# A change to a kernel

A Trainium2 kernel in raw Bass. Each change is traced through the code before it is run; then its result is given, and at the end why.

## The kernel

This version passes the check below. Parts that the changes do not touch are left out, as marked.

~~~python
import concourse.bass as bass
from concourse import mybir
from concourse.alu_op_type import AluOpType as ALU
from contextlib import ExitStack
F32 = mybir.dt.float32
I32 = mybir.dt.int32
BF16 = mybir.dt.bfloat16
F16 = mybir.dt.float16
ACT = mybir.ActivationFunctionType
AX = mybir.AxisListType
DVE_ENGINE = [mybir.EngineType.DVE]
SP_ENGINE = [mybir.EngineType.SP]
P = 128
HEAD = 4
K = 4
GROUP = P * K
WINDOW = 128
SLOTS = 4
SG = 2
ST = SG * K
IG = SLOTS * SG
F = 32
HID = 64
H = 2
ROW = HID + H
PART = 7
BEFORE = 3
SROWS = 64
BIG = 1.0e38
EPS = 1e-5
SLOPE = 0.2
SCRATCH = 16432
CLAMPED = "set-up clamps the starts"
NOWHERE = 1 << 20
CLASSES = ((2, 64, 64), (3, 84, 42), (4, 64, 32), (5, 72, 24), (6, 63, 21), (7, 72, 18), (8, 80, 16), (9, 84, 14),
           (10, 96, 12), (11, 66, 11), (12, 50, 10), (13, 99, 9), (14, 18, 9), (14, 48, 8), (15, 64, 8))
FIRST_TILES = 912
HEAD_TILES = sum(tiles for _, tiles, _ in CLASSES)
WIDEST = max(span for span, _, _ in CLASSES)
ALL_HIGHS = 100
BANK = 512
# ... lines 42 to 47 stand in the diff
    tile = 0
    for span, tiles, per_block in CLASSES:
        yield span, slice(tile, tile + tiles), pieces_of(span)
        tile += tiles
def piece_range(pieces):
    own = [tiles for _, tiles, n in class_ranges() if n == pieces]
    return slice(own[0].start, own[-1].stop)
class Head:
    def __init__(self):
        self.blocks, self.units, self.items = [], [], []
        tile = 0
        for span, tiles, per_block in CLASSES:
            pieces = pieces_of(span)
            size = span * ALL_HIGHS // pieces
            for _ in range(tiles // per_block):
                block, first = len(self.blocks), len(self.units)
# ... lines 64 to 68 left out
                    self.items.append({"tiles": list(range(t, t + step)), "span": span, "first": len(self.units),
                                       "last": len(self.units) + len(banks) // 2 - 1})
# ... lines 71 to 80 left out
        self.read, self.blocks = read, head.blocks[:blocks]
# ... lines 82 to 106 left out
        self.steps = len(self.weight) + 8
# ... lines 108 to 112 left out
        whole, at, adds, n, done = sum(self.weight), {}, {}, 0, 0
# ... lines 114 to 125 left out
    rows = groups // K
# ... lines 127 to 132 left out
class Link:
    def __init__(self, engine, sem):
        self.engine, self.sem, self.count, self.base = engine, sem, 0, 0
    def __call__(self, instruction):
        instruction.then_inc(self.sem, 1)
        self.count += 1
        self.engine.wait_ge(self.sem, self.base + self.count)
    def iteration(self, i, per_iteration, before):
        self.base, self.count = i * per_iteration + before, 0
    def after(self, total):
        self.base, self.count = 0, total
def wide(ap, at, shape):
    return ap.unsqueeze(at).to_broadcast(shape)
def build(nc, x, src, dst, edge_attr, wl_in, bl_in, wr_in, wl_out, bl_out, wr_out,
          w1, b1, w2s, b2s, w2d, b2d, attn, out):
    N, E = x.shape[0], src.shape[0]
    IT, G, J, NCH = sizes(N, E)
    LONG = K * GROUP
    NK = NCH * K
    assert NK == ALL_HIGHS
    FULLJ, RESTJ = E // LONG, E % LONG
# ... lines 154 to 164 left out
    with ExitStack() as whole:
        def sb(name, shape, dt=F32, ctx=whole):
            return ctx.enter_context(nc.sbuf_tensor(name, shape, dt))
        by_slot = {stage: [whole.enter_context(nc.semaphore(f"{stage}_gathered{s}")) for s in range(SLOTS)]
# ... lines 169 to 172 left out
        def new_sem(ctx, name):
            sem = ctx.enter_context(nc.semaphore(name))
            spent.append(sem.num)
            return sem
# ... lines 177 to 182 left out
        ident = sb("ident", [P, P])
        iota = sb("iota", [P, WINDOW])
        unit_col = sb("unit_col", [P, 1])
        pid = sb("pid", [P, 1])
        ones = sb("ones", [1, P])
        attn_sb = sb("attn_sb", [P, HID])
        w_in_t = sb("w_in_t", [4 * F, HID])
# ... lines 190 to 192 left out
        w_out_t = sb("w_out_t", [HID, F])
        w_node = sb("w_node", [F + 1, 2 * ROW + F])
        w1_twice = sb("w1_twice", [HID, F])
        table_a = sb("table_a", [P, NCH * GROUP])
        scratch = sb("scratch", [P, SCRATCH])
        nodes = sb("nodes", [P, NCH, K, F])
        rest = sb("rest", [P, NCH, K, F])
        src_idx = sb("src_idx", [P, G + IG, K], I32)
        dst_rel = sb("dst_rel", [P, G + SG, K])
        e_tab = sb("e_tab", [P, BEFORE + G + SROWS, K, H])
        win = sb("win", [1, G], I32)
        head = Head()
        HB, T1 = len(head.blocks), HEAD_TILES
        JH = -(-T1 // 16)
        assert T1 % ST == 0 and NK * 5 <= 512
        HT = JH * 16
# ... lines 209 to 212 left out
        at = COUNTS
        head_key, at = scratch[:, at:at + HT], at + HT
        head_low, at = scratch[:, at:at + HT], at + HT
        count_up, at = scratch[:, at:at + WIDEST * NK // 2].bitcast(F16), at + WIDEST * NK // 2
        sums, at = scratch[:, at:at + 2 * F].rearrange("p (w f) -> p w f", w=2), at + 2 * F
        places, at = scratch[:, at:at + 2 * WINDOW].rearrange("p (w q) -> p w q", w=2), at + 2 * WINDOW
        lows, at = scratch[:, at:at + RING * P].bitcast(BF16).rearrange("p (i w q) -> p i w q", i=RING, w=2), at + RING * P
        assert at <= SCRATCH
        flat_rest = rest[:, :, :, :].rearrange("p c k f -> p (c k) f")
        general = sb("general", [1, 1], I32)
        attn_whole = sb("attn_whole", [P, HID])
        gath = sb("gath", [P, SLOTS, ST, ROW])
        idx_buf = sb("idx_buf", [P, SLOTS, ST], I32)
        onehot = sb("onehot", [P, 2, ST, WINDOW])
        flat_nodes = nodes[:, :, :, :].rearrange("p c k f -> p (c k) f")
        BIG_W = 2 * F + 2 * ROW
        w_big, add_big = (nodes[:, :, :, :].rearrange("p c k f -> p (c k f)")[:, i * BIG_W:(i + 1) * BIG_W]
                          for i in range(2))
        with ExitStack() as ctx:
# ... lines 232 to 238 stand in the diff
            win_f = sb("win_f", [1, G], F32, ctx)
# ... lines 240 to 256 stand in the diff
            ps_b = ctx.enter_context(nc.psum_tensor("ps_b", [P, 512], F32))
# ... lines 258 to 264 stand in the diff
                                  .rearrange("p (c q) -> p c q", q=P)
# ... lines 266 to 272 stand in the diff
            count_i = flat_rest[:, :, :].rearrange("p a f -> p (a f)")[:, 0:WIDEST * NK].bitcast(I32)
            head_win_f = sb("head_win_f", [1, HB], F32, ctx)
            within = sb("within", [P, len(CLASSES)], F32, ctx)
            column_i = sb("column_i", [P, HB], I32, ctx)
# ... lines 277 to 296 stand in the diff
            turned_used = new_sem(ctx, "turned_used")
            w_turned = new_sem(ctx, "w_turned")
            after_loaded, copies_stored, cols_made, bad_ready, bad_turned = (
                new_sem(ctx, n) for n in ("after_loaded", "copies_stored", "cols_made",
                                                             "bad_ready", "bad_turned"))
            win_ready = new_sem(ctx, "win_ready")
            win_spread = new_sem(ctx, "win_spread")
            block = ctx.enter_context(nc.Block())
            @block.gpsimd
            def _(pool):
                pool.iota(iota_i[:, :], [[1, P]], base=0, channel_multiplier=0).then_inc(iotas, 1)
# ... lines 308 to 335 stand in the diff
                             allow_slow_non_contiguous=True).then_inc(after_loaded, 16)
                sp.wait_ge(pads_set, 2)
                full = N // GROUP
                sp.dma_start(nodes[:, 0:full, :, :].rearrange("p c k f -> p c (k f)"),
                             x[0:full * GROUP, :].rearrange("(c p k) f -> p c (k f)", p=P, k=K)).then_inc(x_loaded, 16)
# ... lines 341 to 347 stand in the diff
                sp.wait_ge(around_set, 2)
                at = BEFORE * GROUP
                sp.dma_start(dst_dram[0:at].rearrange("(p q) -> p q", p=P), lead[:, :]).then_inc(copies_stored, 16)
                sp.dma_start(dst_dram[at:at + J * LONG].rearrange("(j q) -> j q", q=LONG), rows_i[0:J, :])\
                  .then_inc(copies_stored, 16)
                sp.dma_start(dst_dram[at + J * LONG:].rearrange("(p q) -> p q", p=P), trail[:, :])\
                  .then_inc(copies_stored, 16)
                sp.wait_ge(copies_stored, 80)
                sp.wait_ge(src_loaded, 48)
                sp.wait_ge(dst_loaded, 48)
                sp.wait_ge(after_loaded, 16)
# ... lines 359 to 364 stand in the diff
                act.dma_start(wr_back[:, :], wr_out).then_inc(w_loaded, 16)
# ... lines 366 to 372 stand in the diff
                act.dma_start(w_node[F:F + 1, 0:HID], b2s.rearrange("(a f) -> a f", a=1)).then_inc(w_loaded, 16)
                act.dma_start(w_node[F:F + 1, ROW:ROW + HID], b2d.rearrange("(a f) -> a f", a=1)).then_inc(w_loaded, 16)
# ... lines 375 to 423 stand in the diff
                                       ALU.logical_shift_left))
# ... lines 425 to 446 stand in the diff
                    blocks = tiles // per_block
                    starts = start_row[:, tile:tile + tiles]
                    dve.tensor_scalar(limit_row[:, tile:tile + tiles], starts, float(span), None, ALU.add)
                    placed = dve.tensor_scalar(head_win_f[:, b:b + blocks], starts[:, ::per_block], float(N), None,
                                               ALU.min)
                    tile, b = tile + tiles, b + blocks
                link(placed)
                tile, b = 0, 0
# ... lines 455 to 485 stand in the diff
                    blocks = tiles // per_block
                    columns = head_rel[0:per_block * span, b:b + blocks]
                    dve.scalar_tensor_tensor(columns, ps_w[0:per_block * span, 3, b:b + blocks],
                                             within[0:per_block * span, i:i + 1],
# ... lines 490 to 520 stand in the diff
                ends_of_parts = range(PART * IG, min(G, -(-E // GROUP) + 2), PART * IG)
                if ends_of_parts:
                    a, b = ends_of_parts[0], ends_of_parts[-1] + 1
# ... lines 524 to 569 stand in the diff
                b = 0
                for i, (span, tiles, per_block) in enumerate(CLASSES):
                    pe.matmul(ps_w[0:per_block * span, 3, b:b + tiles // per_block],
# ... lines 573 to 578 stand in the diff
                pe.wait_ge(w_loaded, 15 * 16)
                for part in range(4):
# ... lines 581 to 590 stand in the diff
            n0, slots = done // ST, IT * SLOTS - done // ST
            taken, adds = plan.tiles(slots)
            read = plan.read
            lent = sum(1 for step in range(QUARTERS * read) for i, t in taken.get(step, ()) if t == 0)
            def kept_before(b):
                return head.blocks[b]["end"] - plan.first_unit
            with ExitStack() as ctx:
                counts = scratch[:, 0:COUNTS].bitcast(BF16).rearrange("p (w a q) -> p w a q", w=2, a=NK)
# ... lines 599 to 602 left out
                ps_s = ctx.enter_context(nc.psum_tensor(f"{tag}_ps_s", [P, 512], F32))
                sem = lambda n: new_sem(ctx, f"{tag}_{n}")
# ... lines 605 to 611 left out
                opened, padded, cells_made, counted, kept, cut, less, multiplied, summed_up, windowed, \
                    head_added, onehot_ready, summed, tail_added, turned, placed, quarter_used, distant, lent_ready = map(sem, (
                        "opened", "padded", "cells_made", "counted", "kept", "cut", "less", "multiplied",
                        "summed_up", "windowed", "head_added", "onehot_ready", "summed", "tail_added", "turned", "placed",
                        "quarter_used", "distant", "lent_ready"))
                stored = [sem(f"stored{w}") for w in range(2)]
                loaded = [sem(f"loaded{q}") for q in range(2 * QUARTERS)]
# ... lines 619 to 625 stand in the diff
                        pool.sem_inc(opened, 1)
                        for t in range(ST):
                            g, k = (n0 + i) * SG + t // K, t % K
                            pool.indirect_dma_start(
                                out=gath[:, s, t, 0:F], out_offset=None, in_=table_dram,
                                in_offset=bass.IndirectOffsetOnAxis(ap=src_idx[:, g, k:k + 1], axis=0),
                            ).then_inc(gathered[s], 16)
                @block.sync
                def _(sp):
# ... lines 635 to 638 left out
                    for w in range(2 if store else 0):
                        sp.wait_ge(stored[w], (len(plan.blocks) + 1 - w) // 2 * 16)
# ... lines 641 to 651 left out
                def _(act):
                    for i in range(lent):
                        if i >= 2:
                            act.wait_ge(summed, i - 1)
                        for t in range(ST):
                            g, k = (n0 + i) * SG + t // K, t % K
                            far = act.activation(onehot[:, i % 2, t, :], iota[:, :], ACT.Square,
                                                 bias=dst_rel[:, g, k:k + 1], scale=-1.0)
                        far.then_inc(distant, 1)
                        act.wait_ge(distant, i + 1)
                        act.activation(onehot[:, i % 2, :, :], onehot[:, i % 2, :, :], ACT.Relu,
                                       bias=unit_col[:, 0:1], scale=-2.0).then_inc(lent_ready, 1)
                    if values is not None:
                        act.activation(parts[:, :, 0:F], values, ACT.Copy).then_inc(cut, 1)
                    for u, unit in enumerate(head.units[plan.first_unit:plan.end_unit]):
                        b, q, d = unit["block"], unit["size"], unit["span"]
                        if values is not None and u in (4, 8):
                            act.wait_ge(less, u // 4)
                            part = u // 4
                            act.activation(parts[:, :, part * F:(part + 1) * F], carry, ACT.Copy).then_inc(cut, 1)
                        c, odd = divmod(u - TURN, 2)
                        if values is not None and 0 <= c < NCH and not odd:
                            act.wait_ge(turned, c + 1)
                            act.activation(table_a[3 * F:4 * F, c * GROUP:(c + 1) * GROUP]
                                           .rearrange("f (p k) -> f k p", k=K),
                                           ps_s[3 * F:4 * F, :].rearrange("f (k p) -> f k p", k=K), ACT.Copy)\
                               .then_inc(placed, 1)
# ... lines 679 to 691 left out
                        act.activation(to, ps_c[u % 3][:, :, 0:q].rearrange("p h (d a) -> p h a d", d=d),
                                       ACT.Copy).then_inc(kept, 1)
                @block.tensor
                def _(pe):
                    for step in range(plan.steps):
# ... lines 697 to 710 left out
                        if values is not None and 0 <= c < NCH and not odd:
                            if c:
                                pe.wait_ge(placed, c)
# ... lines 714 to 716 left out
                            m.then_inc(turned, 1)
# ... lines 718 to 757 left out
                def _(dve):
                    def make_onehot(i):
                        if i >= 2:
                            dve.wait_ge(summed, i - 1)
                        dve.tensor_tensor(
                            onehot[:, i % 2, :, :], wide(iota[:, :], 1, [P, ST, WINDOW]),
                            wide(dst_rel[:, (n0 + i) * SG:(n0 + i + 1) * SG, :].rearrange("p g k -> p (g k)"), 2,
                                 [P, ST, WINDOW]), ALU.is_equal).then_inc(onehot_ready, 1)
# ... lines 766 to 769 left out
                        for i, tile in enumerate(item["tiles"]):
# ... lines 771 to 843 left out
        def general_sum(tag, rows, table, slots, fill, cleared):
            with ExitStack() as ctx:
                rel = sb(f"{tag}_rel", [P, ST], F32, ctx)
                ps = ctx.enter_context(nc.psum_tensor(f"{tag}_ps", [rows, WINDOW], F32))
# ... lines 848 to 1125 left out
        with ExitStack() as ctx:
# ... lines 1127 to 1139 left out
            SPAN = 5
# ... lines 1141 to 1235 left out
        with ExitStack() as ctx:
# ... lines 1237 to 1240 left out
            ps = [ctx.enter_context(nc.psum_tensor(f"ps_n{i}", [P, K, 256], F32)) for i in range(4)]
            sem = lambda n: new_sem(ctx, f"n1_{n}")
            (pads_set, rows_loaded, places_made, places_stored, projected, squared, var_ready, sqrt_done, rec_done,
             taken) = map(sem, ("pads_set", "rows_loaded", "places_made", "places_stored", "projected", "squared",
                                "var_ready", "sqrt_done", "rec_done", "taken"))
# ... lines 1246 to 1369 left out
            bias = sb("bias", [P, SLOTS, ST * H], F32, ctx)
# ... lines 1371 to 1381 left out
            ps_s = ctx.enter_context(nc.psum_tensor("ps_s", [P, K, P], F32))
# ... lines 1383 to 1848 left out
        with ExitStack() as ctx:
            SPAN = 5
# ... lines 1851 to 1855 left out
            ps = [ctx.enter_context(nc.psum_tensor(f"ps_out{g}", [P, 512], F32)) for g in range(8)]
# ... lines 1857 to 1933 left out
~~~

## The check

Each version is built for the chip and then run in the instruction-level simulator with its race detector on. The run must end, and the outputs must be finite and agree with the reference within bounds. A version can fail by a data race, a semaphore race, a deadlock, NaN or inf, wrong values, a read of memory that it has not written, or a refusal by the build. The simulator fills memory that was never written with NaN and refuses most reads of bytes that still belong to an earlier tile. The race detector takes semaphore waits and drains, with what follows from them, as order. Queue order serves between TensorE's matmuls and transposes, except in the row-tile case below; on another engine it does not order a compute instruction's write after an earlier compute instruction's read, whatever the distance. It also counts as data races, when nothing orders them, two engines on one PSUM bank and 32-partition quadrant, reads included; two matmuls from different row tiles of one tiling mode into one bank and quadrant; and two Pool instructions in which different Q7 cores both read or both write the same 16 partitions, the cores being counted from each operand's start partition. A wait on an engine's compute instruction covers its earlier compute instructions. Most reads of SBUF or PSUM bytes last written under another tensor's name are refused, padding included.

## Change 1, to the kernel above

~~~diff
--- before.py
+++ after.py
@@ -42,6 +42,7 @@
 RING = 4
 LEAD = 2
 QUARTERS = 4
+EARLY = SLOTS
 def pieces_of(span):
     return next(n for n in (1, 2, 4) if span * ALL_HIGHS // n <= BANK)
 def class_ranges():
@@ -232,7 +233,8 @@
             rows_i = scratch[:, 0:LONG].bitcast(I32)
             rows_f = scratch[:, LONG:3 * LONG].rearrange("p (w q) -> p w q", w=2)
             src_rows = onehot[:, :, :, :].rearrange("p a b c -> p (a b c)").bitcast(I32)
-            even = FULLJ // 16 * 16
+            even, last = FULLJ // 16 * 16, min(96, FULLJ // 32 * 32)
+            assert even <= last
             iota_i = sb("iota_i", [P, P], I32, ctx)
             pid_i = sb("pid_i", [P, 1], I32, ctx)
             dst_col = sb("dst_col", [P, G, K], F32, ctx)
@@ -240,17 +242,19 @@
             w_rows = sb("w_rows", [HID, 3, HID], F32, ctx)
             lead = sb("lead", [P, BEFORE * GROUP // P], I32, ctx)
             trail = sb("trail", [P, (SROWS + 1) * GROUP // P], I32, ctx)
-            linear = sb("linear", [F + 1, HID], F32, ctx)
+            linear = sb("linear", [F + 1, 2, HID], F32, ctx)
             around_set = new_sem(ctx, "around_set")
             after_i = sb("after_i", [P, 1], I32, ctx)
             after_f = sb("after_f", [P, 1], F32, ctx)
             mark = sb("mark", [1, 1], F32, ctx)
-            lowest = sb("lowest", [P, 1], F32, ctx)
-            bad = sb("bad", [P, 5], F32, ctx)
+            worst = sb("worst", [P, 1], F32, ctx)
+            bad = sb("bad", [P, 8], F32, ctx)
+            zero_col = sb("zero_col", [P, 1], F32, ctx)
+            beyond = sb("beyond", [P, 1], F32, ctx)
             steps = scratch[:, 3 * LONG:4 * LONG]
             steps_end = 4 * LONG
             assert 2 * HT >= G * K
-            reach = scratch[:, steps_end:steps_end + G * K]
+            seen = [scratch[:, at:at + G * K].rearrange("p (g k) -> p g k", k=K) for at in (steps_end, LONG)]
             bad_row = sb("bad_row", [1, P], F32, ctx)
             ps_t = ctx.enter_context(nc.psum_tensor("ps_t", [P, 16, P], F32))
             ps_w = ctx.enter_context(nc.psum_tensor("ps_w", [P, 4, 128], F32))
@@ -258,7 +262,8 @@
             ps_s = ctx.enter_context(nc.psum_tensor("ps_starts", [P, 2, 512], F32))
             CLASS_COLUMNS = len(CLASSES) * P
             assert CLASS_COLUMNS <= 2 * ST * WINDOW
-            start_row, limit_row = (sb(n, [1, HT], F32, ctx) for n in ("start_row", "limit_row"))
+            limit_row = sb("limit_row", [1, HT], F32, ctx)
+            start_row = e_tab[0:1, :, :, :].rearrange("p g k h -> p (g k h)")[:, CLASS_COLUMNS:CLASS_COLUMNS + HT]
             within_f = onehot[0:1, :, :, :].rearrange("p a b c -> p (a b c)")[:, 0:CLASS_COLUMNS]\
                 .rearrange("p (c q) -> p c q", q=P)
             within_i, spread_i = (table_a[0:rows, at:at + CLASS_COLUMNS].bitcast(I32)
@@ -266,7 +271,7 @@
                                   for rows, at in ((1, 0), (64, CLASS_COLUMNS)))
             assert steps_end + 3 * HT <= COUNTS
             low_i, high_i, dst_v = (scratch[:, steps_end + i * HT:steps_end + (i + 1) * HT] for i in range(3))
-            quarter = low_i
+            quarter, offset = low_i, high_i
             low_i, high_i = low_i.bitcast(I32), high_i.bitcast(I32)
             of_rest = flat_rest[:, :, :].rearrange("p a f -> p (a f)")
             src_v = of_rest[:, WIDEST * NK:WIDEST * NK + HT].bitcast(I32)
@@ -277,20 +282,23 @@
             column_f = sb("column_f", [P, HB], F32, ctx)
             spread_f = e_tab[0:64, :, :, :].rearrange("p g k h -> p (g k h)")[:, 0:CLASS_COLUMNS]\
                 .rearrange("p (c q) -> p c q", q=P)
-            within_made, columns_loaded, head_turned, head_used, starts_ready, starts_spread, limits_ready, \
+            within_made, columns_loaded, starts_ready, starts_spread, limits_ready, \
                 limits_spread, within_ready, head_placed, head_spread, limits_used = (
                     new_sem(ctx, n) for n in (
-                        "within_made", "columns_loaded", "head_turned", "head_used", "starts_ready", "starts_spread",
+                        "within_made", "columns_loaded", "starts_ready", "starts_spread",
                         "limits_ready", "limits_spread", "within_ready", "head_placed", "head_spread",
                         "limits_used"))
             pads_set = new_sem(ctx, "pads_set")
+            src_pads, dst_pads, zeroed, steps_made, rel_made, offset_made, checked = (
+                new_sem(ctx, n) for n in ("src_pads", "dst_pads", "zeroed", "steps_made", "rel_made", "offset_made",
+                                          "checked"))
+            full_groups, rest_rows = E // GROUP, E % GROUP // K
+            CHECKS = 4 + 2 * bool(rest_rows)
             src_loaded = new_sem(ctx, "src_loaded")
             dst_loaded = new_sem(ctx, "dst_loaded")
             x_loaded = new_sem(ctx, "x_loaded")
             w_loaded = new_sem(ctx, "w_loaded")
             iotas = new_sem(ctx, "iotas")
-            consts = new_sem(ctx, "consts")
-            src_used = new_sem(ctx, "src_used")
             link_sem = new_sem(ctx, "setup_link")
             rows_ready = new_sem(ctx, "rows_ready")
             turned = new_sem(ctx, "turned")
@@ -308,28 +316,35 @@
                 pool.iota(pid_i[:, :], [[0, 1]], base=0, channel_multiplier=1).then_inc(iotas, 1)
                 pool.memset(nodes[:, N // GROUP:NCH, :, :], 0.0).then_inc(pads_set, 1)
                 pool.memset(w_node[:, :], 0.0).then_inc(pads_set, 1)
+                pool.memset(column_i[:, :], 0).then_inc(pads_set, 1)
                 pool.memset(lead[:, :], -1).then_inc(around_set, 1)
                 pool.memset(trail[:, :], NOWHERE).then_inc(around_set, 1)
-                pool.memset(table_a[0:3 * F, 2 * CLASS_COLUMNS:], 0.0)
-                pool.memset(column_i[:, :], 0).then_inc(pads_set, 1)
+                pool.memset(within_i[:, :, :], 0).then_inc(within_made, 1)
                 pool.iota(count_i, [[1, WIDEST * NK]], base=0, channel_multiplier=0).then_inc(within_made, 1)
-                pool.memset(spread_i, 1).then_inc(within_made, 1)
-                pool.memset(within_i[:, :, :], 0).then_inc(within_made, 1)
                 pool.wait_ge(within_made, 3)
                 for i, (span, _, per_block) in enumerate(CLASSES):
                     pool.iota(spread_i[:, i, 0:per_block * span].rearrange("p (t d) -> p t d", d=span),
                               [[1, per_block], [0, span]], base=0, channel_multiplier=-1).then_inc(within_made, 1)
                     pool.iota(within_i[:, i, 0:per_block * span].rearrange("a (t d) -> a t d", d=span),
                               [[0, per_block], [1, span]], base=0, channel_multiplier=0).then_inc(within_made, 1)
-                pool.wait_ge(within_ready, 1)
-                pool.memset(table_a[0:3 * F, 0:2 * CLASS_COLUMNS], 0.0)
+                pool.wait_ge(turned_used, 2)
+                for i in range(EARLY):
+                    for t in range(ST):
+                        g, k = (FIRST_TILES // ST + i) * SG + t // K, t % K
+                        pool.indirect_dma_start(
+                            out=gath[:, i, t, 0:F], out_offset=None, in_=x,
+                            in_offset=bass.IndirectOffsetOnAxis(ap=src_idx[:, g, k:k + 1], axis=0),
+                        ).then_inc(by_slot["sum_x"][i], 16)
             @block.sync
             def _(sp):
-                sp.wait_ge(consts, 1)
-                for rows, values, landed in ((rows_i, dst, dst_loaded), (src_rows, src, src_loaded)):
-                    for lo, hi in ((0, even), (even, FULLJ)):
-                        sp.dma_start(rows[lo:hi, :], values[lo * LONG:hi * LONG].rearrange("(j q) -> j q", q=LONG))\
-                          .then_inc(landed, 16)
+                loads = ((src_rows, src, src_loaded, src_pads), (rows_i, dst, dst_loaded, dst_pads))
+                for rows, values, landed, _ in loads:
+                    sp.dma_start(rows[0:even, :], values[0:even * LONG].rearrange("(j q) -> j q", q=LONG))\
+                      .then_inc(landed, 16)
+                for rows, values, landed, pads in loads:
+                    sp.wait_ge(pads, 1)
+                    sp.dma_start(rows[even:FULLJ, :], values[even * LONG:FULLJ * LONG].rearrange("(j q) -> j q", q=LONG))\
+                      .then_inc(landed, 16)
                     sp.dma_start(rows[FULLJ:FULLJ + 1, 0:RESTJ],
                                  values[FULLJ * LONG:E].rearrange("(j q) -> j q", q=RESTJ)).then_inc(landed, 16)
                 sp.dma_start(after_i[0:FULLJ, :], dst[LONG:E:LONG].rearrange("(j a) -> j a", a=1),
@@ -341,7 +356,7 @@
                 left = (N - full * GROUP) // K
                 sp.dma_start(nodes[0:left, full, :, :].rearrange("p k f -> p (k f)"),
                              x[full * GROUP:N, :].rearrange("(p k) f -> p (k f)", k=K)).then_inc(x_loaded, 16)
-                sp.wait_ge(rows_ready, 1)
+                sp.wait_ge(rows_ready, 2)
                 sp.dma_start(drow_dram, rows_f[0:J, 1, :]).then_inc(copies_stored, 16)
                 sp.wait_ge(cols_made, 1)
                 sp.dma_start(dcol_dram, dst_col[:, :, :].rearrange("p g k -> p (g k)")).then_inc(copies_stored, 16)
@@ -359,6 +374,14 @@
                 sp.wait_ge(x_loaded, 32)
             @block.scalar
             def _(act):
+                tile, b = 0, 0
+                act.wait_ge(pads_set, 3)
+                for span, tiles, per_block in CLASSES:
+                    blocks = tiles // per_block
+                    act.dma_start(column_i[0:per_block, b:b + blocks],
+                                  dst[tile * P:(tile + tiles) * P:P].rearrange("(b t) -> t b", b=blocks),
+                                  allow_slow_non_contiguous=True).then_inc(columns_loaded, 16)
+                    tile, b = tile + tiles, b + blocks
                 act.dma_start(w_rows[0:HID, 0, 0:F], wl_in).then_inc(w_loaded, 16)
                 act.dma_start(w_rows[0:HID, 1, 0:F], wr_in).then_inc(w_loaded, 16)
                 act.dma_start(w_rows[0:F, 2, :], wl_out).then_inc(w_loaded, 16)
@@ -366,7 +389,6 @@
                 act.dma_start(b_in[:, :], bl_in.rearrange("(f a) -> f a", a=1)).then_inc(w_loaded, 16)
                 act.dma_start(b_out[3 * F:4 * F, :], bl_out.rearrange("(f a) -> f a", a=1)).then_inc(w_loaded, 16)
                 act.dma_start(attn_sb[:, :], attn.rearrange("a h f -> a (h f)").to_broadcast([P, HID])).then_inc(w_loaded, 16)
-                act.wait_ge(pads_set, 2)
                 act.dma_start(w_node[0:F, 0:HID], w2s).then_inc(w_loaded, 16)
                 act.dma_start(w_node[0:F, ROW:ROW + HID], w2d).then_inc(w_loaded, 16)
                 act.dma_start(w_node[0:F, 2 * ROW:2 * ROW + F], w1).then_inc(w_loaded, 16)
@@ -375,49 +397,74 @@
                 act.dma_start(w_node[F:F + 1, 2 * ROW:2 * ROW + F], b1.rearrange("(a f) -> a f", a=1)).then_inc(w_loaded, 16)
                 act.dma_start(w1_twice[0:F, :], w1).then_inc(w_loaded, 16)
                 act.dma_start(w1_twice[F:HID, :], w1).then_inc(w_loaded, 16)
-                tile, b = 0, 0
-                act.wait_ge(pads_set, 3)
-                for span, tiles, per_block in CLASSES:
-                    blocks = tiles // per_block
-                    act.dma_start(column_i[0:per_block, b:b + blocks],
-                                  dst[tile * P:(tile + tiles) * P:P].rearrange("(b t) -> t b", b=blocks),
-                                  allow_slow_non_contiguous=True).then_inc(columns_loaded, 16)
-                    tile, b = tile + tiles, b + blocks
+                act.wait_ge(rows_ready, 1)
+                nothing = zero_col[0:3 * F, 0:1]
+                act.activation(table_a[0:3 * F, 2 * CLASS_COLUMNS:],
+                               nothing.to_broadcast([3 * F, NCH * GROUP - 2 * CLASS_COLUMNS]), ACT.Copy)\
+                   .then_inc(zeroed, 1)
+                act.wait_ge(within_ready, 1)
+                act.activation(table_a[0:3 * F, 0:2 * CLASS_COLUMNS], nothing.to_broadcast([3 * F, 2 * CLASS_COLUMNS]),
+                               ACT.Copy).then_inc(zeroed, 1)
+                act.wait_ge(steps_made, 1)
+                act.activation(steps[0:J, :], steps[0:J, :], ACT.Relu, scale=-1.0, accum_out=bad[0:J, 0:1])\
+                   .then_inc(checked, 1)
+                act.wait_ge(rel_made, 1)
+                act.activation(seen[0][:, 0:full_groups, :], dst_rel[:, 0:full_groups, :], ACT.Relu, scale=-1.0,
+                               accum_out=bad[:, 1:2]).then_inc(checked, 1)
+                act.activation(seen[1][:, 0:full_groups, :], dst_rel[:, 0:full_groups, :], ACT.Relu,
+                               bias=beyond[:, 0:1], accum_out=bad[:, 2:3]).then_inc(checked, 1)
+                if rest_rows:
+                    partial = dst_rel[0:rest_rows, full_groups, :]
+                    act.activation(seen[0][0:rest_rows, full_groups, :], partial, ACT.Relu, scale=-1.0,
+                                   accum_out=bad[0:rest_rows, 5:6]).then_inc(checked, 1)
+                    act.activation(seen[1][0:rest_rows, full_groups, :], partial, ACT.Relu,
+                                   bias=beyond[0:rest_rows, 0:1], accum_out=bad[0:rest_rows, 6:7]).then_inc(checked, 1)
+                act.wait_ge(offset_made, 1)
+                act.activation(dst_v[:, 0:T1], dst_v[:, 0:T1], ACT.Relu, bias=unit_col[:, 0:1], accum_out=bad[:, 4:5])\
+                   .then_inc(checked, 1)
                 act.wait_ge(w_loaded, 15 * 16)
                 act.wait_ge(columns_loaded, len(CLASSES) * 16)
             @block.vector
             def _(dve):
                 link = Link(dve, link_sem)
-                last = min(96, FULLJ // 32 * 32)
-                link(dve.memset(src_rows[last:P, :], 0))
-                link(dve.memset(rows_i[last:P, :], NOWHERE))
-                link(dve.memset(after_i[:, :], NOWHERE))
-                dve.memset(ones[:, :], 1.0).then_inc(consts, 1)
+                dve.memset(src_rows[last:J, RESTJ:LONG], 0).then_inc(src_pads, 1)
+                dve.memset(after_i[:, :], NOWHERE)
+                dve.memset(rows_i[last:J, RESTJ:LONG], NOWHERE).then_inc(dst_pads, 1)
+                dve.memset(ones[:, :], 1.0)
+                dve.memset(unit_col[:, :], 1.0)
+                dve.memset(zero_col[:, :], 0.0)
+                dve.memset(beyond[:, :], 1.0 - WINDOW)
+                dve.memset(bad[:, :], 0.0)
+                dve.memset(src_idx[:, G:G + IG, :], 0)
+                dve.memset(dst_rel[:, G:G + SG, :], float(NOWHERE))
                 dve.wait_ge(iotas, 2)
-                dve.tensor_copy(iota[:, :], iota_i[:, 0:WINDOW])
-                dve.memset(unit_col[:, :], 1.0)
                 link(dve.tensor_copy(pid[:, :], pid_i[:, :]))
                 link(dve.tensor_scalar(ident[:, :], iota_i[:, :], pid[:, 0:1], None, ALU.is_equal))
-                dve.memset(bad[:, :], 0.0)
+                dve.tensor_copy(iota[:, :], iota_i[:, 0:WINDOW])
+                dve.memset(spread_i, 1).then_inc(within_made, 1)
+                dve.wait_ge(src_loaded, 48)
+                dve.tensor_copy(rows_f[0:J, 0, :], src_rows[0:J, :]).then_inc(rows_ready, 1)
                 dve.wait_ge(dst_loaded, 48)
-                link(dve.tensor_copy(rows_f[0:J, 1, :], rows_i[0:J, :]))
-                dve.wait_ge(src_loaded, 48)
-                link(dve.tensor_copy(rows_f[0:J, 0, :], src_rows[0:J, :]))
-                dve.memset(ones[:, :], 1.0).then_inc(rows_ready, 1)
-                dve.wait_ge(turned, 1)
-                dve.tensor_copy(src_idx[:, 0:G, :].rearrange("p (j c) k -> p j (c k)", c=K),
-                                ps_t[:, :, 0:J].rearrange("p a j -> p j a")).then_inc(turned_used, 1)
-                dve.memset(src_idx[:, G:G + IG, :], 0)
-                dve.wait_ge(turned, 2)
-                link(dve.tensor_copy(dst_col[:, :, :].rearrange("p (j c) k -> p j (c k)", c=K),
-                                     ps_t[:, :, 0:J].rearrange("p a j -> p j a")))
+                dve.tensor_copy(rows_f[0:J, 1, :], rows_i[0:J, :]).then_inc(rows_ready, 1)
+                def turned_half(to, v, count):
+                    half = v % 2
+                    dve.wait_ge(turned, v + 1)
+                    return dve.tensor_copy(to[:, :, half * 8:(half + 1) * 8],
+                                           ps_t[:, half * 8:(half + 1) * 8, 0:count].rearrange("p a j -> p j a"))\
+                        .then_inc(turned_used, 1)
+                by_row = lambda ap: ap[:, 0:G, :].rearrange("p (j c) k -> p j (c k)", c=K)
+                for v in (0, 1):
+                    turned_half(by_row(src_idx), v, J)
+                for v in (2, 3):
+                    turned_half(by_row(dst_col), v, J)
+                dve.wait_ge(turned_used, 4)
                 link(dve.tensor_scalar(win_f[:, :], dst_col[0:1, :, 0], float(N), None, ALU.min))
                 dve.tensor_copy(win[:, :], win_f[:, :]).then_inc(win_ready, 1)
                 dve.memset(mark[:, :], 1.0).then_inc(cols_made, 1)
-                dve.wait_ge(head_turned, 1)
-                dve.tensor_copy(src_v[:, :].rearrange("p (j c) -> p j c", c=16),
-                                ps_t[:, :, 0:JH].rearrange("p a j -> p j a")).then_inc(head_used, 1)
-                dve.wait_ge(head_used, 1)
+                by_tile = lambda ap: ap[:, :].rearrange("p (j c) -> p j c", c=16)
+                for v in (4, 5):
+                    turned_half(by_tile(src_v), v, JH)
+                dve.wait_ge(turned_used, 6)
                 link(dve.tensor_scalar(low_i[:, :], src_v[:, :], 2, P - 1, ALU.logical_shift_right, ALU.bitwise_and))
                 dve.tensor_copy(head_low[:, :], low_i[:, :])
                 link(dve.tensor_scalar(high_i[:, :], src_v[:, :], 9, 2, ALU.logical_shift_right,
@@ -425,22 +472,15 @@
                 link(dve.tensor_scalar(src_v[:, :], src_v[:, :], K - 1, None, ALU.bitwise_and))
                 link(dve.tensor_tensor(src_v[:, :], high_i[:, :], src_v[:, :], ALU.add))
                 link(dve.tensor_copy(head_key[:, :], src_v[:, :]))
-                for pieces in (2, 4):
-                    own = piece_range(pieces)
-                    link(dve.tensor_scalar(quarter[:, own], head_key[:, own], float(NK // pieces), None, ALU.is_ge))
-                    for i in range(2, pieces):
-                        link(dve.scalar_tensor_tensor(quarter[:, own], head_key[:, own], float(NK // pieces * i),
-                                                      quarter[:, own], ALU.is_ge, ALU.add))
-                for span, own, pieces in class_ranges():
-                    if pieces > 1:
-                        keyed = dve.scalar_tensor_tensor(head_key[:, own], quarter[:, own],
-                                                         float(NK // pieces * (span - 1)), head_key[:, own],
-                                                         ALU.mult, ALU.add)
-                link(keyed)
-                dve.wait_ge(head_turned, 2)
-                link(dve.tensor_copy(dst_v[:, :].rearrange("p (j c) -> p j c", c=16),
-                                     ps_t[:, :, 0:JH].rearrange("p a j -> p j a")))
+                for v in (6, 7):
+                    turned_half(by_tile(dst_v), v, JH)
+                dve.wait_ge(turned_used, 8)
                 dve.tensor_copy(start_row[:, :], dst_v[0:1, :]).then_inc(starts_ready, 1)
+                dve.wait_ge(within_made, 3 + 2 * len(CLASSES))
+                dve.tensor_scalar(spread_f, spread_i, 0, None, ALU.is_equal)
+                dve.wait_ge(columns_loaded, len(CLASSES) * 16)
+                dve.tensor_copy(column_f[:, :], column_i[:, :])
+                dve.tensor_copy(within_f[:, :, :], within_i[:, :, :]).then_inc(within_ready, 1)
                 dve.wait_ge(starts_ready, 1)
                 tile, b = 0, 0
                 for span, tiles, per_block in CLASSES:
@@ -455,31 +495,46 @@
                 for span, tiles, per_block in CLASSES:
                     blocks = tiles // per_block
                     limits = limit_row[:, tile:tile + tiles].rearrange("a (b t) -> a b t", b=blocks)
-                    placed = dve.scalar_tensor_tensor(
+                    dve.scalar_tensor_tensor(
                         limits, wide(head_win_f[:, b:b + blocks], 2, [1, blocks, per_block]), float(WINDOW), limits,
                         ALU.add, ALU.min)
                     tile, b = tile + tiles, b + blocks
-                link(placed)
                 dve.tensor_copy(head_win[:, :], head_win_f[:, :]).then_inc(limits_ready, 1)
+                for pieces in (2, 4):
+                    own = piece_range(pieces)
+                    link(dve.tensor_scalar(quarter[:, own], head_key[:, own], float(NK // pieces), None, ALU.is_ge))
+                    for i in range(2, pieces):
+                        link(dve.scalar_tensor_tensor(quarter[:, own], head_key[:, own], float(NK // pieces * i),
+                                                      quarter[:, own], ALU.is_ge, ALU.add))
+                for span, own, pieces in class_ranges():
+                    if pieces > 1:
+                        dve.scalar_tensor_tensor(head_key[:, own], quarter[:, own], float(NK // pieces * (span - 1)),
+                                                 head_key[:, own], ALU.mult, ALU.add)
                 dve.wait_ge(starts_spread, 1)
-                link(dve.tensor_tensor(dst_v[:, 0:T1], dst_v[:, 0:T1],
-                                       ps_s[:, :, :].rearrange("p a q -> p (a q)")[:, 0:T1], ALU.subtract))
+                dve.tensor_tensor(offset[:, 0:T1], dst_v[:, 0:T1],
+                                  ps_s[:, :, :].rearrange("p a q -> p (a q)")[:, 0:T1], ALU.subtract)\
+                   .then_inc(limits_used, 1)
+                dve.wait_ge(limits_used, 1)
                 for pieces in (1, 2, 4):
                     own = piece_range(pieces)
-                    keyed = dve.scalar_tensor_tensor(head_key[:, own], dst_v[:, own], float(NK // pieces),
-                                                     head_key[:, own], ALU.mult, ALU.add)
-                link(keyed)
-                link(dve.tensor_tensor(dst_v[:, 0:T1], dst_v[:, 0:T1],
-                                       ps_s[:, :, :].rearrange("p a q -> p (a q)")[:, 0:T1], ALU.add))
-                dve.memset(mark[:, :], 1.0).then_inc(limits_used, 1)
-                dve.wait_ge(within_made, 3 + 2 * len(CLASSES))
+                    dve.scalar_tensor_tensor(head_key[:, own], offset[:, own], float(NK // pieces), head_key[:, own],
+                                             ALU.mult, ALU.add)
+                dve.wait_ge(win_spread, 1)
+                dve.tensor_tensor(dst_rel[:, 0:G, :], dst_col[:, :, :], wide(ps_b[:, 0:G], 2, [P, G, K]), ALU.subtract)\
+                   .then_inc(rel_made, 1)
+                dve.wait_ge(after_loaded, 16)
+                link(dve.tensor_copy(after_f[:, :], after_i[:, :]))
+                dve.tensor_tensor(steps[0:J, 0:LONG - 1], rows_f[0:J, 1, 1:LONG], rows_f[0:J, 1, 0:LONG - 1],
+                                  ALU.subtract)
+                dve.tensor_tensor(steps[0:J, LONG - 1:LONG], after_f[0:J, :], rows_f[0:J, 1, LONG - 1:LONG],
+                                  ALU.subtract).then_inc(steps_made, 1)
                 dve.tensor_copy(count_up, count_i)
-                dve.tensor_scalar(spread_f, spread_i, 0, None, ALU.is_equal)
-                dve.wait_ge(columns_loaded, len(CLASSES) * 16)
-                dve.tensor_copy(column_f[:, :], column_i[:, :])
-                dve.tensor_copy(within_f[:, :, :], within_i[:, :, :]).then_inc(within_ready, 1)
+                dve.wait_ge(limits_spread, 1)
+                dve.tensor_tensor(dst_v[:, 0:T1], dst_v[:, 0:T1],
+                                  ps_s[:, :, :].rearrange("p a q -> p (a q)")[:, 0:T1], ALU.subtract)\
+                   .then_inc(offset_made, 1)
                 dve.wait_ge(head_spread, 1)
-                link(dve.tensor_copy(within[:, :], ps_w[:, 0, 0:len(CLASSES)]))
+                dve.tensor_copy(within[:, :], ps_w[:, 0, 0:len(CLASSES)])
                 link(dve.tensor_copy(head_rel[:, :], ps_w[:, 1, 0:HB]))
                 b = 0
                 for i, (span, tiles, per_block) in enumerate(CLASSES):
@@ -490,31 +545,21 @@
                                              columns, ALU.add, ALU.subtract)
                     b += blocks
                 dve.memset(mark[:, :], 1.0).then_inc(head_placed, 1)
-                dve.wait_ge(win_spread, 1)
-                dve.tensor_tensor(dst_rel[:, 0:G, :], dst_col[:, :, :],
-                                  wide(ps_b[:, 0:G], 2, [P, G, K]), ALU.subtract)
-                dve.memset(dst_rel[:, G:G + SG, :], float(NOWHERE))
-                dve.wait_ge(after_loaded, 16)
-                link(dve.tensor_copy(after_f[:, :], after_i[:, :]))
-                link(dve.tensor_tensor(steps[0:J, 0:LONG - 1], rows_f[0:J, 1, 1:LONG], rows_f[0:J, 1, 0:LONG - 1],
-                                       ALU.subtract))
-                link(dve.tensor_tensor(steps[0:J, LONG - 1:LONG], after_f[0:J, :], rows_f[0:J, 1, LONG - 1:LONG],
-                                       ALU.subtract))
-                link(dve.tensor_reduce(lowest[0:J, :], steps[0:J, :], AX.X, ALU.min))
-                link(dve.tensor_scalar(bad[0:J, 0:1], lowest[0:J, :], 0.0, None, ALU.is_lt))
-                real = dst_rel[:, 0:G, :].rearrange("p g k -> p (g k)")
-                link(dve.tensor_reduce(lowest[:, :], real, AX.X, ALU.min))
-                link(dve.tensor_scalar(bad[:, 1:2], lowest[:, :], 0.0, None, ALU.is_lt))
-                link(dve.scalar_tensor_tensor(reach, real, float(NOWHERE // 2), real, ALU.is_lt, ALU.mult))
-                link(dve.tensor_reduce(lowest[:, :], reach, AX.X, ALU.max))
-                link(dve.tensor_scalar(bad[:, 2:3], lowest[:, :], float(WINDOW), None, ALU.is_ge))
-                dve.wait_ge(limits_spread, 1)
-                link(dve.tensor_tensor(dst_v[:, 0:T1], dst_v[:, 0:T1],
-                                       ps_s[:, :, :].rearrange("p a q -> p (a q)")[:, 0:T1], ALU.subtract))
-                link(dve.tensor_reduce(lowest[:, :], dst_v[:, 0:T1], AX.X, ALU.max))
-                link(dve.tensor_scalar(bad[:, 4:5], lowest[:, :], 0.0, None, ALU.is_ge))
-                link(dve.tensor_reduce(lowest[:, :], bad[:, :], AX.X, ALU.max))
-                dve.tensor_copy(bad[:, 3:4], lowest[:, :]).then_inc(bad_ready, 1)
+                dve.wait_ge(w_loaded, 15 * 16)
+                link(dve.tensor_copy(attn_whole[:, :], attn_sb[:, :]))
+                dve.tensor_scalar(attn_sb[:, :], attn_sb[:, :], 1.0 - SLOPE, None, ALU.mult)
+                for i, first in enumerate((0, ROW)):
+                    dve.tensor_tensor(linear[:, i, :], w_node[:, first:first + HID], attn_whole[0:F + 1, :], ALU.mult)
+                link(dve.memset(mark[:, :], 1.0))
+                link(dve.tensor_scalar(linear[:, :, :], linear[:, :, :], SLOPE, None, ALU.mult))
+                for i, first in enumerate((0, ROW)):
+                    dve.tensor_reduce(w_node[:, first + HID:first + ROW],
+                                      linear[:, i, :].rearrange("p (h f) -> p h f", h=H), AX.X, ALU.add)
+                dve.wait_ge(w_turned, 1)
+                dve.tensor_copy(w_in_t[:, :], ps_w[:, 2, 0:HID])
+                dve.tensor_copy(w_out_t[:, :], ps_w[0:HID, 2, HID:HID + F])
+                dve.wait_ge(checked, CHECKS)
+                dve.tensor_reduce(worst[:, :], bad[:, :], AX.X, ALU.max).then_inc(bad_ready, 1)
                 dve.wait_ge(bad_turned, 1)
                 link(dve.tensor_copy(bad_row[:, :], ps_b[0:1, 0:P]))
                 link(dve.tensor_reduce(bad_row[:, 0:1], bad_row[:, :], AX.X, ALU.max))
@@ -524,46 +569,36 @@
                     link(dve.tensor_tensor(bad_row[:, 1:1 + len(ends_of_parts)], win_f[:, a:b:PART * IG],
                                            win_f[:, a - 2:b - 2:PART * IG], ALU.is_equal))
                     link(dve.tensor_reduce(bad_row[:, 0:1], bad_row[:, 0:1 + len(ends_of_parts)], AX.X, ALU.max))
-                dve.tensor_copy(general[:, :], bad_row[:, 0:1])
-                dve.wait_ge(w_loaded, 15 * 16)
-                link(dve.tensor_copy(attn_whole[:, :], attn_sb[:, :]))
-                link(dve.tensor_scalar(attn_sb[:, :], attn_sb[:, :], 1.0 - SLOPE, None, ALU.mult))
-                for first in (0, ROW):
-                    link(dve.tensor_tensor(linear[:, :], w_node[:, first:first + HID], attn_whole[0:F + 1, :], ALU.mult))
-                    link(dve.tensor_scalar(linear[:, :], linear[:, :], SLOPE, None, ALU.mult))
-                    link(dve.tensor_reduce(w_node[:, first + HID:first + ROW],
-                                           linear[:, :].rearrange("p (h f) -> p h f", h=H), AX.X, ALU.add))
-                dve.wait_ge(w_turned, 1)
-                dve.tensor_copy(w_in_t[:, :], ps_w[:, 2, 0:HID])
-                dve.tensor_copy(w_out_t[:, :], ps_w[0:HID, 2, HID:HID + F])
+                dve.tensor_scalar(general[:, :], bad_row[:, 0:1], 1.0, None, ALU.min)
             @block.tensor
             def _(pe):
+                def turn(v):
+                    which, half = divmod(v, 2)
+                    if v >= 2:
+                        pe.wait_ge(turned_used, v - 1)
+                    for a in range(half * 8, (half + 1) * 8):
+                        if which < 2:
+                            c, k = divmod(a, K)
+                            t = pe.transpose(ps_t[:, a, 0:J], rows_f[0:J, which, c * GROUP + k:(c + 1) * GROUP:K],
+                                             ident[0:J, 0:J])
+                        else:
+                            t = pe.transpose(ps_t[:, a, 0:JH], rows_f[0:JH, which - 2, a * P:(a + 1) * P],
+                                             ident[0:JH, 0:JH])
+                    t.then_inc(turned, 1)
                 pe.wait_ge(rows_ready, 1)
-                for which in range(2):
-                    if which:
-                        pe.wait_ge(turned_used, 1)
-                    for c in range(K):
-                        for k in range(K):
-                            t = pe.transpose(ps_t[:, c * K + k, 0:J],
-                                             rows_f[0:J, which, c * GROUP + k:(c + 1) * GROUP:K], ident[0:J, 0:J])
-                    t.then_inc(turned, 1)
-                for which in range(2):
-                    if which:
-                        pe.wait_ge(head_used, 1)
-                    else:
-                        pe.wait_ge(win_ready, 1)
-                    for c in range(16):
-                        t = pe.transpose(ps_t[:, c, 0:JH], rows_f[0:JH, which, c * P:(c + 1) * P], ident[0:JH, 0:JH])
-                    t.then_inc(head_turned, 1)
+                turn(0)
+                turn(1)
+                pe.wait_ge(rows_ready, 2)
+                for v in range(2, 6):
+                    turn(v)
+                pe.wait_ge(win_ready, 1)
+                pe.matmul(ps_b[:, 0:G], ones[0:1, :], win_f[0:1, :], start=True, stop=True).then_inc(win_spread, 1)
+                turn(6)
+                turn(7)
                 pe.wait_ge(starts_ready, 1)
                 pe.matmul(ps_s[:, 0, 0:512], ones[0:1, :], start_row[0:1, 0:512], start=True, stop=True)
                 pe.matmul(ps_s[:, 1, 0:T1 - 512], ones[0:1, :], start_row[0:1, 512:T1], start=True, stop=True)\
                   .then_inc(starts_spread, 1)
-                pe.wait_ge(limits_used, 1)
-                pe.wait_ge(limits_ready, 1)
-                pe.matmul(ps_s[:, 0, 0:512], ones[0:1, :], limit_row[0:1, 0:512], start=True, stop=True)
-                pe.matmul(ps_s[:, 1, 0:T1 - 512], ones[0:1, :], limit_row[0:1, 512:T1], start=True, stop=True)\
-                  .then_inc(limits_spread, 1)
                 pe.wait_ge(within_ready, 1)
                 for i in range(len(CLASSES)):
                     pe.transpose(ps_w[:, 0, i:i + 1], within_f[0:1, i, :], ident[0:1, 0:1])
@@ -573,6 +608,11 @@
                               spread_f[0:per_block, i, 0:per_block * span],
                               column_f[0:per_block, b:b + tiles // per_block], start=True, stop=True)
                     b += tiles // per_block
+                pe.wait_ge(limits_used, 1)
+                pe.wait_ge(limits_ready, 1)
+                pe.matmul(ps_s[:, 0, 0:512], ones[0:1, :], limit_row[0:1, 0:512], start=True, stop=True)
+                pe.matmul(ps_s[:, 1, 0:T1 - 512], ones[0:1, :], limit_row[0:1, 512:T1], start=True, stop=True)\
+                  .then_inc(limits_spread, 1)
                 pe.matmul(ps_w[:, 1, 0:HB], ones[0:1, :], head_win_f[0:1, :], start=True, stop=True)\
                   .then_inc(head_spread, 1)
                 pe.wait_ge(head_placed, 1)
@@ -581,10 +621,8 @@
                     pe.matmul(ps_w[part * F:(part + 1) * F, 2, 0:HID], w_rows[0:HID, part // 3, 0:F],
                               ident[0:HID, 0:HID], start=True, stop=True)
                 pe.transpose(ps_w[0:HID, 2, HID:HID + F], w_rows[0:F, 2, :], ident[0:F, 0:F]).then_inc(w_turned, 1)
-                pe.wait_ge(win_ready, 1)
-                pe.matmul(ps_b[:, 0:G], ones[0:1, :], win_f[0:1, :], start=True, stop=True).then_inc(win_spread, 1)
                 pe.wait_ge(bad_ready, 1)
-                pe.transpose(ps_b[0:1, 0:P], bad[:, 3:4], ident[:, :]).then_inc(bad_turned, 1)
+                pe.transpose(ps_b[0:1, 0:P], worst[:, :], ident[:, :]).then_inc(bad_turned, 1)
         TURN = 150
         def segment_sum_pass(tag, table_dram, values, carry, plan, store):
             done = plan.blocks[-1]["tile"] + plan.blocks[-1]["tiles"]
@@ -619,7 +657,7 @@
                 block = ctx.enter_context(nc.Block())
                 @block.gpsimd
                 def _(pool):
-                    for i in range(slots):
+                    for i in range(EARLY if values is not None else 0, slots):
                         s = i % SLOTS
                         if i >= SLOTS:
                             pool.wait_ge(summed, i - SLOTS + 1)
~~~

### Trace

1. Hunks in order.
- Constant `EARLY = SLOTS` (4).
- `last` moves up, with an assert `even <= last`.
- - `linear` gains a dimension; `bad` now has 8 columns; `worst`, `zero_col`, `beyond` are new; `reach` becomes two `seen` views of `scratch`.
- `start_row` moves into `e_tab`; `offset` aliases `high_i`.
- Semaphores: `head_turned`, `head_used`, `consts`, `src_used` go; `src_pads`, `dst_pads`, `zeroed`, `steps_made`, `rel_made`, `offset_made`, `checked` come.
- Pool: the `table_a` zeroing leaves, and 4 × 8 gathers into `gath` are added.
- SP: the first loads go unguarded, the rest behind pads.
- ACT: column loads move up; it zeroes `table_a` and runs the checks.
- DVE: fewer links, half-wise turns, reordered work.
- PE: `turn(v)` in halves, and matmuls reordered.
- The first pass starts Pool's loop at `EARLY` when `values is not None`.

2. Sizes. The `CLASSES` tile counts sum to 1024, so T1 = 1024, JH = 64, HT = 1024. The first 13 classes sum to 912, which is `FIRST_TILES`. `e_tab` holds (3+G+64)·8 values; `start_row` needs columns 1920..2944, so G ≥ 301 suffices. The gathers read groups up to (114+3)·2+1 = 235. E is not printed; G = 4J, and `dst_col` is regrouped by that J.

3. Do the unguarded loads collide with the pads? The memset is `src_rows[last:J, RESTJ:LONG]` and the early DMA writes rows `0:even`; `assert even <= last` separates them. Rows `even:FULLJ` are loaded after `sp.wait_ge(pads, 1)`. Row FULLJ takes columns 0:RESTJ from DMA and the rest from the memset, so every byte of `[0:J]` is written. The `after_i` memset precedes the `dst_pads` memset on DVE, so its wait covers it. Rows J..P are no longer set, but the readers are `rows_f[0:J]`, `rows_f[0:JH]`, `src_rows[0:J]` and `rows_i[0:J]`; J < JH would break the head turns, yet the 1024 tiles fill 64 rows of 16 tiles.

4. The turns by hand. A half of `ps_t` is 8·128·4 = 4096 bytes, two banks, so the halves share none. `turn(2)` waits `turned_used` 1, i.e. copy 0 has read the same half; `turn(5)` waits 4 and `turn(7)` waits 6. DVE copy v waits `turned` v+1. `win_ready` follows copies 2 and 3, while PE asks for it after `turn(5)`, which needs only four copies. No cycle appears. PSUM holds 4+1+1+2 = 8 banks.

5. Pool and `within_made`. Pool's two increments and DVE's `memset(spread_i, 1)` make 3, and no other increment comes before `pool.wait_ge(within_made, 3)`, so only that full set meets the wait. DVE waits 33 before `spread_f`. ACT overwrites `table_a[0:3F, 0:3840]` after `within_ready`, whose DVE instruction stands behind both readers. The wide part starts at column 3840 and touches neither view. `zero_col` precedes `rows_ready` 1. Nobody waits on `zeroed`; the printed ACT checks come later, and their `checked` wait covers the zeroing.

6. Same-engine hazards on DVE after the lost links.
- `head_low` reads `low_i`, and `quarter` overwrites it much later; the `link` on `high_i` covers the copy.
- `offset` overwrites `high_i` after the linked add.
- The `limit_row` loop is closed by `link(placed)`. The unlinked second loop is read only by PE, behind `limits_ready`.
- The `head_key` keyed writes are covered by `dve.wait_ge(limits_used, 1)`, which also orders the later in-place write of `dst_v` after its read.
- `linear` is closed by `link(dve.memset(mark...))`, then a linked scaling.
- Scaling `attn_sb` comes after the linked copy to `attn_whole`.

7. `seen` against its neighbours. `seen[0]` begins at 8192 and the assert keeps it inside `low_i` and `high_i`, below `dst_v` at 10240. ACT writes it after `rel_made`, and every DVE use of `quarter` and `offset` stands before that increment. `seen[1]` begins at 2048, in `rows_f[:, 0]`, whose last readers are turns 4 and 5; DVE waited `turned` 6 before `rel_made`. G·K ≤ 2048 keeps it out of `rows_f[:, 1]`, and J ≤ 128 gives 16·128 = 2048 at most. The steps at 6144..8192 are separate.

8. Check arithmetic. Relu(−step) is positive only for a descent. Relu(rel−127) is positive from 128 for integers. Relu(dst−limit+1) is positive from zero. The partial group uses `rest_rows` partitions, leaving out the pad edges, as wanted. `bad` is zeroed before ACT's first accumulator write. `CHECKS` counts 1+2+1, plus 2 for the partial group. `min` with 1.0 then makes the flag. Scalar pointers are [P, 1] SBUF operands, which ACT may read.

9. PSUM and the new PE order. `ps_s` is rewritten after `limits_used`, which follows DVE's read. `ps_w` is one bank: PE's columns 0, 3 and 1 end at `head_spread`, DVE reads, and column 2 follows `head_placed`. `ps_b` is written for `win_spread`, read for `dst_rel`, and rewritten after `bad_ready`. DVE's `limits_spread` wait needs `within_ready` and `limits_ready`, both incremented earlier on DVE. ACT waits `steps_made` then `rel_made`; DVE issues them the other way round without waiting on ACT between, so nothing cycles.

10. Early gathers. Pool waits `turned_used` 2, so all of `src_idx[:, 0:G]` is written. The Trainium skill's DMA page says data has landed only at the full increment; each slot gets 8·16 = 128 on its own `by_slot["sum_x"][i]`, the amount the skipped trip gave. `gath` is a whole-kernel tensor, so the name holds. Trip i = 4 still waits `summed` 1 before refilling slot 0. The index formula matches the pass if `n0` = 114; the plan's call is left out.

11. Does skipping four trips lose anything else? `pool.sem_inc(opened, 1)` stands in the loop body outside the `if`, so `opened` ends at slots−4 instead of slots. The printed lines show no wait on `opened`; any waiter is in omitted lines, unchanged by the diff. A wait for the last slot's number would hang; a wait for a small number would not. This stays open. Whether another call also passes `values` is likewise not printed.

12. Weighing. The printed set-up orders every reused buffer. The riskiest visible access is ACT's `seen[0]` over `offset`, closed by `act.wait_ge(rel_made, 1)`. The remaining risk is the smaller count on `opened`, which would appear as a hang. On the printed lines the forecast is a pass.

Verdict before the run: it passes the check (chance of passing: 64 in 100).

### Result

The version passed the check. It also gave the right result on a Trainium2 chip.

## Why change 1 passed

A near version failed with a data race:

~~~text
RaceCondition: Single-core race (core 0)
READ(e_tab) without proper synchronization with prior op WRITE(e_tab) which is DVE instruction #34, but this READ is only synchronized with DVE instructions through #33.
Prior Instruction I-321 : DVE TensorCopy wait:S[turned_used]>=8 out=[dt.float32@e_tab_set+1920:[[3672, 1], [1, 1024]]] in=[dt.float32@scratch_set+10240:[[16432, 1], [1, 1024]]]  update:S[starts_ready]++1
[cut]
~~~

From that version to this one:

~~~diff
--- before.py
+++ after.py
@@ -482,4 +482,5 @@
                 dve.tensor_copy(column_f[:, :], column_i[:, :])
                 dve.tensor_copy(within_f[:, :, :], within_i[:, :, :]).then_inc(within_ready, 1)
+                dve.wait_ge(starts_ready, 1)
                 tile, b = 0, 0
                 for span, tiles, per_block in CLASSES:
~~~

The place where the near version broke is the vector engine's read-back of its own `start_row`. `dve.tensor_copy(start_row[:, :], dst_v[0:1, :]).then_inc(starts_ready, 1)` writes it, and the class loop then reads `starts = start_row[:, tile:tile + tiles]`. The change moves `start_row` into `e_tab` and puts three instructions between write and read (`spread_f`, `column_f`, `within_f`). None of the waits among those covers the copy: they wait on `within_made` and `columns_loaded`, which that copy does not increment. The kept line `dve.wait_ge(starts_ready, 1)` closes it.

The near version lacks only that line. Its message names the TensorCopy that writes `e_tab` at 1920, 1024 elements wide, and increments `starts_ready`. The READ was synchronized only through #33, while the write was #34. The cut message does not print the reader; it is likely the first `limit_row` `tensor_scalar`, since the tensor engine's read follows its own `pe.wait_ge(starts_ready, 1)`.

The deciding rule shows in the message: on the vector engine, later compute instructions on the queue do not replace a wait or an explicit drain. The Trainium skill's VectorE page likewise says the drain does not make a same-engine read-after-write safe, though one intervening operation removed the stale reads it measured. The near version on the chip is not run. The kernel before the change has the same wait directly after the copy.

The trace in hindsight. The forecast was right. The decisive hazard, `start_row` written and read back on the vector engine, is missing from step 6: it names the `limit_row` loop's `link(placed)` but not the wait in front of that loop. Step 12 calls the `seen[0]` write over `offset` the riskiest visible access; the near run breaks at `e_tab` instead. The message's row of 3672 settles step 2's need: 3672 / 8 − 67 gives G = 392, above 301, and the early gathers reach group 235. The pass settles step 11's doubt about `opened` for this run, which ended; that step, and the `n0` = 114 in step 10, rested on left-out lines.

To carry over. When set-up work on the vector engine is reordered and links are dropped, list each buffer that engine writes and then reads itself, and find a wait that covers the write; instructions placed between them gave the checker no order here.
